# A change to a kernel

A Trainium2 kernel in Tile for eight cores. Each change is traced through the code before it is run; then its result is given, and at the end why.

## The reference

~~~python
import numpy as np
import jax
import jax.numpy as jnp
def _softmax(x, axis=-1):
    return jax.nn.softmax(x, axis=axis)
def _gelu(x):
    return jax.nn.gelu(x, approximate=True)
def _silu(x):
    return jax.nn.silu(x)
def _sigmoid(x):
    return jax.nn.sigmoid(x)
def _layernorm(x, axis=-1, eps=1e-05):
    m = jnp.mean(x, axis=axis, keepdims=True)
    v = jnp.var(x, axis=axis, keepdims=True)
    return (x - m) / jnp.sqrt(v + eps)
def _scatter_add(tgt, idx, src, axis=0):
    return tgt.at[idx].add(src)
def _segment_sum(src, seg, n):
    return jax.ops.segment_sum(src, seg, n)
kernel_name = 'mk_seq_postln_d1_jaxref_r4_31288a'
def setup_float32(seed: int=0):
    np.random.seed(seed)
    _w = jnp.asarray
    def _L0_attn_setup():
        import math
        import jax, jax.numpy as jnp
        import numpy as np
        B, S, D, H = (2, 512, 256, 16)
        HD = D // H
        LAMBDA_MAX = 0.5
        AMP_EPS = 1e-06
        def _amp_norm(t):
            a = jax.nn.softplus(t)
            return a / jnp.sqrt(jnp.mean(a * a, axis=-1, keepdims=True) + AMP_EPS)
        key = jax.random.key(0)
        ks = jax.random.split(key, 8)
        x = jax.random.normal(ks[0], (B, S, D), jnp.float32)
        w = lambda k, std: std * jax.random.normal(k, (D, D), jnp.float32)
        return {'x': x, 'Wq': w(ks[1], 0.02), 'Wk': w(ks[2], 0.02), 'Wv': w(ks[3], 0.02), 'Wo': w(ks[4], 0.02), 'Wqp': w(ks[5], 0.005), 'Wkp': w(ks[6], 0.005), 'lambda_raw': jnp.full((H,), float(np.arctanh(0.5)), jnp.float32)}
    _L0_attn_in = _L0_attn_setup()
    def _L0_ffn_setup():
        import jax, jax.numpy as jnp
        import numpy as np
        DIM = 256
        HID = 512
        OUT = 256
        NE = 8
        TOPK = 2
        def _xavier(key, shape):
            fan_in, fan_out = (shape[-2], shape[-1])
            lim = jnp.sqrt(6.0 / (fan_in + fan_out))
            return jax.random.uniform(key, shape, jnp.float32, -lim, lim)
        key = jax.random.key(0)
        ks = jax.random.split(key, 8)
        X = jax.random.normal(ks[0], (4, 256, DIM), jnp.float32)
        W1 = _xavier(ks[1], (NE, DIM, HID))
        W3 = _xavier(ks[2], (NE, DIM, HID))
        W2 = _xavier(ks[3], (NE, HID, OUT))
        b1 = jnp.zeros((NE, HID), jnp.float32)
        b3 = jnp.zeros((NE, HID), jnp.float32)
        b2 = jnp.zeros((NE, OUT), jnp.float32)
        Wg = _xavier(ks[4], (DIM, NE))
        bg = jnp.zeros((NE,), jnp.float32)
        Wf = _xavier(ks[5], (OUT, OUT))
        bf = jnp.zeros((OUT,), jnp.float32)
        return {'X': X, 'W1': W1, 'b1': b1, 'W3': W3, 'b3': b3, 'W2': W2, 'b2': b2, 'Wg': Wg, 'bg': bg, 'Wf': Wf, 'bf': bf}
    _L0_ffn_in = _L0_ffn_setup()
    _d = {'L0_attn_x': _L0_attn_in['x'], 'L0_attn_Wq': _L0_attn_in['Wq'], 'L0_attn_Wk': _L0_attn_in['Wk'], 'L0_attn_Wv': _L0_attn_in['Wv'], 'L0_attn_Wo': _L0_attn_in['Wo'], 'L0_attn_Wqp': _L0_attn_in['Wqp'], 'L0_attn_Wkp': _L0_attn_in['Wkp'], 'L0_attn_lambda_raw': _L0_attn_in['lambda_raw'], 'L0_ffn_W1': _L0_ffn_in['W1'], 'L0_ffn_b1': _L0_ffn_in['b1'], 'L0_ffn_W3': _L0_ffn_in['W3'], 'L0_ffn_b3': _L0_ffn_in['b3'], 'L0_ffn_W2': _L0_ffn_in['W2'], 'L0_ffn_b2': _L0_ffn_in['b2'], 'L0_ffn_Wg': _L0_ffn_in['Wg'], 'L0_ffn_bg': _L0_ffn_in['bg'], 'L0_ffn_Wf': _L0_ffn_in['Wf'], 'L0_ffn_bf': _L0_ffn_in['bf']}
    _x0 = _d['L0_attn_x']
    _d['L0_attn_x'] = jax.random.normal(jax.random.fold_in(jax.random.key(0), 1), (2, 2048, 256), dtype=_x0.dtype)
    del _x0
    return _d
def reference_float32(L0_attn_x, L0_attn_Wq, L0_attn_Wk, L0_attn_Wv, L0_attn_Wo, L0_attn_Wqp, L0_attn_Wkp, L0_attn_lambda_raw, L0_ffn_W1, L0_ffn_b1, L0_ffn_W3, L0_ffn_b3, L0_ffn_W2, L0_ffn_b2, L0_ffn_Wg, L0_ffn_bg, L0_ffn_Wf, L0_ffn_bf):
    def _L0_attn_ref(x, Wq, Wk, Wv, Wo, Wqp, Wkp, lambda_raw):
        import math
        import jax, jax.numpy as jnp
        import numpy as np
        B, S, D, H = (2, 512, 256, 16)
        HD = D // H
        LAMBDA_MAX = 0.5
        AMP_EPS = 1e-06
        def _amp_norm(t):
            a = jax.nn.softplus(t)
            return a / jnp.sqrt(jnp.mean(a * a, axis=-1, keepdims=True) + AMP_EPS)
        b, s, d = x.shape
        split = lambda t: t.reshape(b, s, H, HD)
        q = split(x @ Wq)
        k = split(x @ Wk)
        v = split(x @ Wv)
        scale = 1.0 / math.sqrt(HD)
        scores_dot = jnp.einsum('bihd,bjhd->bhij', q, k) * scale
        q_amp = _amp_norm(q)
        k_amp = _amp_norm(k)
        q_phi = math.pi * jnp.tanh(split(x @ Wqp))
        k_phi = math.pi * jnp.tanh(split(x @ Wkp))
        q_cos = q_amp * jnp.cos(q_phi)
        q_sin = q_amp * jnp.sin(q_phi)
        k_cos = k_amp * jnp.cos(k_phi)
        k_sin = k_amp * jnp.sin(k_phi)
        scores_phase = (jnp.einsum('bihd,bjhd->bhij', q_cos, k_cos) + jnp.einsum('bihd,bjhd->bhij', q_sin, k_sin)) * scale
        lam = (LAMBDA_MAX * jnp.tanh(lambda_raw))[None, :, None, None]
        scores = scores_dot + lam * scores_phase
        causal = jnp.tril(jnp.ones((s, s), bool))
        scores = jnp.where(causal[None, None], scores, -jnp.inf)
        attn = jax.nn.softmax(scores, axis=-1)
        out = jnp.einsum('bhij,bjhd->bihd', attn, v).reshape(b, s, d)
        return out @ Wo
    def _L0_ffn_ref(X, W1, b1, W3, b3, W2, b2, Wg, bg, Wf, bf):
        import jax, jax.numpy as jnp
        import numpy as np
        DIM = 256
        HID = 512
        OUT = 256
        NE = 8
        TOPK = 2
        def _xavier(key, shape):
            fan_in, fan_out = (shape[-2], shape[-1])
            lim = jnp.sqrt(6.0 / (fan_in + fan_out))
            return jax.random.uniform(key, shape, jnp.float32, -lim, lim)
        gating = jax.nn.softmax(X @ Wg + bg, axis=-1)
        top_k_indices = jnp.argsort(gating, axis=-1)[..., -TOPK:]
        h1 = jnp.einsum('bsd,edh->bseh', X, W1) + b1
        h3 = jnp.einsum('bsd,edh->bseh', X, W3) + b3
        h = jax.nn.silu(h1 * h3)
        expert_outputs = jnp.einsum('bseh,eho->bseo', h, W2) + b2
        topk_out = jnp.take_along_axis(expert_outputs, top_k_indices[..., None], axis=2)
        topk_w = jnp.take_along_axis(gating, top_k_indices, axis=-1)
        mixed = jnp.sum(topk_w[..., None] * topk_out, axis=2)
        return mixed @ Wf + bf
    x = L0_attn_x
    x = _layernorm(x + _L0_attn_ref(x, L0_attn_Wq, L0_attn_Wk, L0_attn_Wv, L0_attn_Wo, L0_attn_Wqp, L0_attn_Wkp, L0_attn_lambda_raw), axis=-1)
    x = _layernorm(x + _L0_ffn_ref(x, L0_ffn_W1, L0_ffn_b1, L0_ffn_W3, L0_ffn_b3, L0_ffn_W2, L0_ffn_b2, L0_ffn_Wg, L0_ffn_bg, L0_ffn_Wf, L0_ffn_bf), axis=-1)
    return x
_drawn_inputs = setup_float32
def setup_float32(seed=0):
    import zlib
    import numpy as np
    out = dict(_drawn_inputs(seed))
    spreads = {'L0_attn_lambda_raw': (0.5493061542510986, 0.6),
     'L0_ffn_b1': (0.0, 0.273),
     'L0_ffn_b3': (0.0, 0.275),
     'L0_ffn_b2': (0.0, 0.1),
     'L0_ffn_bg': (0.0, 0.1),
     'L0_ffn_bf': (0.0, 0.1)}
    factors = {'L0_attn_Wq': 8.0,
     'L0_attn_Wk': 8.0,
     'L0_attn_Wv': 5.633,
     'L0_attn_Wo': 5.587,
     'L0_attn_Wqp': 8.0,
     'L0_attn_Wkp': 8.0}
    for name, (base, spread) in spreads.items():
        noise = np.random.default_rng([zlib.crc32(name.encode()), seed]).standard_normal(out[name].shape)
        drawn = base * np.exp(spread * noise) if base else spread * noise
        out[name] = jnp.asarray(drawn.astype(out[name].dtype))
    for name, factor in factors.items():
        out[name] = (out[name] * factor).astype(out[name].dtype)
    return out
def setup_inputs():
    return {k: jnp.asarray(v).astype(jnp.bfloat16) for k, v in setup_float32(0).items()}
def reference(**inputs):
    out = reference_float32(**{k: v.astype(jnp.float32) for k, v in inputs.items()})
    return jax.tree.map(lambda v: v.astype(jnp.bfloat16), out)
~~~

## The kernel

This version passes the check below.

~~~python
import math
import concourse.bass as bass
import concourse.tile as tile
from concourse import mybir
FP32 = mybir.dt.float32
BF16 = mybir.dt.bfloat16
I32 = mybir.dt.int32
ACT = mybir.ActivationFunctionType
ALU = mybir.AluOpType
AX = mybir.AxisListType
N_CORES = 8
S = 2048
D = 256
NH = 4
NE = 8
HID = 512
SHIFT = 22.0
L_MIN = 1.0e-26
L_MAX = 1.0e30
FP16 = mybir.dt.float16
I16 = mybir.dt.int16
AMP_EPS = 1e-6
LN_EPS = 1e-5
GROUPS = [list(range(8))]
BLOCKS = [(0, 512), (512, 512), (1024, 512), (1536, 512)]
def input_shard_spec():
    col = (None, ("core_b", "hbm"))
    return {
        "L0_attn_Wq": col,
        "L0_attn_Wk": col,
        "L0_attn_Wv": col,
        "L0_attn_Wqp": col,
        "L0_attn_Wkp": col,
        "L0_attn_lambda_raw": (("core_b", "hbm"),),
    }
MAGIC = 1597463007.0
def rsqrt_newton(nc, pool, out, var, mul, eps, n, tag):
    v = pool.tile([128, n], FP32, tag="nv" + tag, name="nv" + tag)
    vh = pool.tile([128, n], FP32, tag="nh" + tag, name="nh" + tag)
    y = pool.tile([128, n], FP32, tag="ny" + tag, name="ny" + tag)
    a = pool.tile([128, n], FP32, tag="na" + tag, name="na" + tag)
    nc.vector.tensor_scalar(v[:], var, mul, eps, op0=ALU.mult, op1=ALU.add)
    nc.vector.tensor_scalar(y[:].bitcast(I32), v[:].bitcast(I32), -0.5, MAGIC, op0=ALU.mult, op1=ALU.add)
    nc.vector.tensor_scalar(vh[:], v[:], -0.5, None, op0=ALU.mult)
    for it in range(2):
        dst = out if it == 1 else y[:]
        nc.vector.tensor_tensor(a[:], y[:], y[:], ALU.mult)
        nc.vector.tensor_tensor(a[:], a[:], vh[:], ALU.mult)
        nc.vector.scalar_tensor_tensor(dst, a[:], 1.5, y[:], op0=ALU.add, op1=ALU.mult)
def ln_stats(nc, pool, x, eng, T):
    st = pool.tile([128, 6], FP32, tag="ln_st", name="ln_st")[0:T]
    mv = pool.tile([128, 2], FP32, tag="ln_mv", name="ln_mv")[0:T]
    v = pool.tile([128, 1], FP32, tag="ln_v", name="ln_v")[0:T]
    vh = pool.tile([128, 1], FP32, tag="ln_vh", name="ln_vh")[0:T]
    y = pool.tile([128, 3], FP32, tag="ln_y", name="ln_y")[0:T]
    nc.vector.bn_stats(st, x)
    nc.vector.bn_aggr(mv, st)
    eng.tensor_scalar(v, mv[:, 1:2], LN_EPS, None, op0=ALU.add)
    eng.tensor_scalar(y[:, 0:1].bitcast(I32), v.bitcast(I32), -0.5, MAGIC, op0=ALU.mult, op1=ALU.add)
    eng.tensor_scalar(vh, v, -0.5, None, op0=ALU.mult)
    for i in range(2):
        a = pool.tile([128, 1], FP32, tag=f"ln_a{i}", name="ln_a")[0:T]
        eng.tensor_scalar(a, y[:, i : i + 1], y[:, i : i + 1], vh, op0=ALU.mult, op1=ALU.mult)
        eng.tensor_scalar(y[:, i + 1 : i + 2], a, 1.5, y[:, i : i + 1], op0=ALU.add, op1=ALU.mult)
    return mv[:, 0:1], y[:, 2:3]
def kernel(tc, ins, outs):
    ET = mybir.EngineType
    with tc.manual_schedule(engines={ET.PE, ET.Activation, ET.DVE, ET.SP, ET.Pool}):
        _body(tc, ins, outs)
def _body(tc, ins, outs):
    nc = tc.nc
    out = outs[0]
    x = ins["L0_attn_x"]
    pid = nc.sync.partition_id()
    bidx = pid // 4
    ctx_pools = []
    def open_pool(cm):
        p = cm.__enter__()
        ctx_pools.append(cm)
        return p
    const = open_pool(tc.sbuf_pool(name="const", bufs=1))
    feat = open_pool(tc.sbuf_pool(name="feat", bufs=1))
    prep = open_pool(tc.sbuf_pool(name="prep", bufs=1))
    wts = open_pool(tc.sbuf_pool(name="wts", bufs=1))
    work = open_pool(tc.sbuf_pool(name="work", bufs=2))
    psS = open_pool(tc.psum_pool(name="psS", bufs=2))
    psO = open_pool(tc.psum_pool(name="psO", bufs=1))
    psR = open_pool(tc.psum_pool(name="psR", bufs=1))
    late, turn = [False], [0]
    def ring3(shape, dt, name):
        turn[0] = (turn[0] + 1) % 3
        return psR.tile(shape, dt, tag=("m", "h1", "h3")[turn[0]], name=name)
    def ring(shape, dt, name, tag="m"):
        if late[0]:
            return ring3(shape, dt, name)
        return psR.tile(shape, dt, tag=tag, name=name)
    def kview(a, p=128):
        return a[:, :].rearrange("(c p) n -> p c n", p=p)
    ident = const.tile([128, 128], FP32, name="ident")
    identb = const.tile([128, 128], BF16, name="identb")
    nc.gpsimd.memset(ident[:], 1.0)
    nc.gpsimd.affine_select(
        out=ident[:], in_=ident[:], pattern=[[-1, 128]], compare_op=ALU.is_equal,
        fill=0.0, base=0, channel_multiplier=1,
    )
    nc.scalar.preload_act_table(ACT.Softplus)
    xs = feat.tile([128, 16, D], BF16, tag="xs", name="xs")
    xv = x[bass.ds(bidx, 1), :, :].rearrange("o (n p) d -> p (o n) d", p=128)
    for c in range(4):
        nc.sync.dma_start(out=xs[:, 4 * c : 4 * c + 4, :], in_=xv[:, 4 * c : 4 * c + 4, :])
    wqk = const.tile([128, 2, 128], BF16, name="wqk")
    wph = const.tile([128, 2, 128], BF16, name="wph")
    wv = const.tile([128, 2, 64], BF16, name="wv")
    lamb = const.tile([128, 1], BF16, name="lamb")
    nc.scalar.dma_start(out=wqk[:, :, 0:64], in_=kview(ins["L0_attn_Wq"]))
    nc.scalar.dma_start(out=wqk[:, :, 64:128], in_=kview(ins["L0_attn_Wk"]))
    nc.scalar.dma_start(out=wph[:, :, 0:64], in_=kview(ins["L0_attn_Wqp"]))
    nc.scalar.dma_start(out=wph[:, :, 64:128], in_=kview(ins["L0_attn_Wkp"]))
    nc.scalar.dma_start(out=wv[:], in_=kview(ins["L0_attn_Wv"]))
    for h in range(NH):
        src = ins["L0_attn_lambda_raw"][h : h + 1].unsqueeze(0).broadcast_to([16, 1])
        nc.gpsimd.dma_start(out=lamb[16 * h : 16 * h + 16, :], in_=src)
    W13 = wts.tile([128, NE, 4, HID], BF16, name="W13")
    Wr = wts.tile([128, NE, HID], BF16, name="Wr")
    W2 = wts.tile([128, NE, 4, D], BF16, name="W2")
    def load13(e):
        nc.sync.dma_start(out=W13[0:64, e], in_=kview(ins["L0_ffn_W1"][e], 64))
        nc.sync.dma_start(out=W13[64:128, e], in_=kview(ins["L0_ffn_W3"][e], 64))
    def load2(e):
        nc.sync.dma_start(out=W2[:, e], in_=kview(ins["L0_ffn_W2"][e]))
    for lo, n in ((0, "L0_ffn_W1"), (64, "L0_ffn_W3")):
        nc.sync.dma_start(
            out=Wr[lo : lo + 64], in_=ins[n][:, 0, :].unsqueeze(0).broadcast_to([64, NE, HID])
        )
    Wo = wts.tile([128, 2, D], BF16, name="Wo")
    Wf = wts.tile([128, 2, D], BF16, name="Wf")
    Wg = wts.tile([128, 2, NE], BF16, name="Wg")
    Wgr = wts.tile([128, NE], BF16, name="Wgr")
    bg = wts.tile([1, NE], BF16, name="bg")
    Wgf = wts.tile([128, 2, NE], FP32, name="Wgf")
    b2T = wts.tile([128, 2, NE], BF16, name="b2T")
    b2f = wts.tile([NE, D], BF16, name="b2f")
    bfb = wts.tile([128, D], BF16, name="bfb")
    XR = wts.tile([128, len(BLOCKS), D], BF16, name="XR")
    nc.sync.dma_start(out=Wo[:], in_=kview(ins["L0_attn_Wo"]))
    nc.sync.dma_start(out=Wg[:], in_=kview(ins["L0_ffn_Wg"]))
    nc.sync.dma_start(out=Wgr[:], in_=ins["L0_ffn_Wg"][0:1, :].broadcast_to([128, NE]))
    nc.sync.dma_start(out=bg[:], in_=ins["L0_ffn_bg"][:].unsqueeze(0))
    nc.sync.dma_start(out=bfb[:], in_=ins["L0_ffn_bf"][:].unsqueeze(0).broadcast_to([128, D]))
    nc.sync.dma_start(out=Wf[:], in_=kview(ins["L0_ffn_Wf"]))
    with nc.allow_non_contiguous_dma("small bias load"):
        for kc in range(2):
            nc.sync.dma_start(
                out=b2T[:, kc, :], in_=ins["L0_ffn_b2"][:, 128 * kc : 128 * kc + 128].rearrange("e p -> p e")
            )
    def load_rows():
        for I, (q0, W) in enumerate(BLOCKS):
            n = W // 8
            for b in range(2):
                xr = x[b, q0 : q0 + W, :].rearrange("(k s a) d -> s a k d", s=8, a=16)
                nc.sync.dma_start(
                    out=XR[n * b : n * b + n, I, :],
                    in_=xr[bass.ds(pid, 1)].rearrange("o a k d -> (o a) k d"),
                )
    for e in range(4):
        load13(e)
    load2(0)
    halfpi = const.tile([128, 1], FP32, name="halfpi")
    nc.vector.memset(halfpi[:], math.pi / 2)
    scol = const.tile([128, 1], FP32, name="scol")
    nc.vector.memset(scol[0:64, :], 0.25)
    nc.vector.memset(scol[64:128, :], 1.0)
    lcol = const.tile([128, 1], FP32, name="lcol")
    nc.vector.memset(lcol[64:128, :], 1.0)
    nc.vector.tensor_copy(identb[:], ident[:])
    bo = const.tile([128, 8], BF16, name="bo")
    nc.gpsimd.memset(bo[:], 1.0)
    nc.gpsimd.affine_select(
        out=bo[:], in_=bo[:], pattern=[[-16, 8]], compare_op=ALU.is_ge,
        fill=0.0, base=0, channel_multiplier=1,
    )
    nc.gpsimd.affine_select(
        out=bo[:], in_=bo[:], pattern=[[16, 8]], compare_op=ALU.is_ge,
        fill=0.0, base=15, channel_multiplier=-1,
    )
    F = prep.tile([128, 4, S], BF16, name="F")
    SelW = prep.tile([128, 16, 8, 16], BF16, name="SelW")
    nc.gpsimd.memset(SelW[:], 1.0)
    nc.gpsimd.affine_select(
        out=SelW[:].rearrange("p k g d -> p (k g) d"), in_=SelW[:].rearrange("p k g d -> p (k g) d"),
        pattern=[[-1, 128], [0, 16]], compare_op=ALU.is_equal, fill=0.0, base=0, channel_multiplier=1,
    )
    V1 = feat.tile([128, 16, NH, 32], BF16, name="v1")
    nc.gpsimd.memset(V1[:], 0.0)
    nc.gpsimd.memset(V1[:, :, :, 0:1], 1.0)
    dmask = const.tile([128, 2, 128], BF16, name="dmask")
    nc.gpsimd.memset(dmask[:], 3.0e38)
    nc.gpsimd.affine_select(
        out=dmask[:], in_=dmask[:], pattern=[[0, 2], [1, 128]], compare_op=ALU.is_ge,
        fill=0.0, base=0, channel_multiplier=-1,
    )
    nc.gpsimd.memset(F[:, 3, :], 0.0)
    def sub(eng, e, k):
        eng.tensor_tensor(
            W13[:, e, 2 * k : 2 * k + 2], W13[:, e, 2 * k : 2 * k + 2],
            Wr[:, e, :].unsqueeze(1).broadcast_to([128, 2, HID]), ALU.subtract,
        )
    sub(nc.gpsimd, 1, 0)
    sub(nc.gpsimd, 1, 1)
    QF = [feat.tile([128, S], BF16, name=f"qf{p}") for p in range(2)]
    KF = [feat.tile([128, S], BF16, name=f"kf{p}") for p in range(2)]
    xT = prep.tile([128, 2, S], BF16, name="xT")
    amp = prep.tile([128, S], BF16, name="amp")
    sq = prep.tile([128, S], BF16, tag="sq", name="sq")
    th = prep.tile([128, S], FP16, name="th")
    ab = prep.tile([128, S], FP16, name="ab")
    an = prep.tile([128, S], BF16, name="an")
    H = [slice(0, 1024), slice(1024, 2048)]
    C = [slice(512 * c, 512 * c + 512) for c in range(4)]
    def proj(dst, w, c):
        for kc in range(2):
            nc.tensor.matmul(dst, lhsT=w[:, kc, :], rhs=xT[:, kc, C[c]], start=(kc == 0), stop=(kc == 1))
    def xpose(c):
        tp = ring3([128, 2, 4, 128], BF16, "tp")
        for kc in range(2):
            for n in range(4):
                nc.tensor.transpose(tp[:, kc, n, :], xs[:, 4 * c + n, 128 * kc : 128 * kc + 128], identb[:])
        nc.vector.tensor_copy(xT[:, :, C[c]].rearrange("p k (n t) -> p k n t", n=4), tp[:])
    pa = [psS.tile([128, 1024], FP32, tag="S", name="pa") for _ in range(2)]
    def proj_a(c):
        proj(pa[c // 2][:, 512 * (c % 2) : 512 * (c % 2) + 512], wqk, c)
    def proj_b(c):
        t = ring3([128, 512], FP32, "pb")
        proj(t[:], wph, c)
        nc.scalar.activation(th[:, C[c]], t[:], ACT.Tanh)
    def softplus(h):
        nc.scalar.activation(amp[:, H[h]], pa[h][:], ACT.Softplus)
        nc.vector.tensor_tensor(sq[:, H[h]], amp[:, H[h]], amp[:, H[h]], ALU.mult)
    def inv_rms():
        ss = ring3([128, 128], FP32, "ss")
        for k in range(16):
            nc.tensor.matmul(
                ss[:, 8 * k : 8 * k + 8], lhsT=sq[:, 128 * k : 128 * k + 128], rhs=bo[:], start=True, stop=True
            )
        rs = prep.tile([128, 128], FP32, name="rs")
        rsqrt_newton(nc, prep, rs[:], ss[:], 1.0 / 16.0, AMP_EPS, 128, "amp")
        return rs
    def spread(rs):
        rTp = ring3([128, 128], FP32, "rTp")
        nc.tensor.transpose(rTp[:], rs[:], ident[:])
        rT = prep.tile([128, 128], BF16, name="rT")
        nc.vector.tensor_copy(rT[:], rTp[:])
        return rT
    def norm_amp(c, rT):
        ps = ring3([128, 4, 128], FP32, "ps")
        for k in range(4):
            nc.tensor.matmul(
                ps[:, k, :], lhsT=SelW[:, 4 * c + k].rearrange("p g d -> p (g d)"), rhs=rT[:],
                start=True, stop=True,
            )
        nc.vector.scalar_tensor_tensor(
            an[:, C[c]], amp[:, C[c]], lcol[:, 0:1], ps[:].rearrange("p k t -> p (k t)"),
            op0=ALU.mult, op1=ALU.mult,
        )
    def values(g):
        tv = ring3([128, 8, 64], FP32, "tv")
        for n in range(8):
            for kc in range(2):
                nc.tensor.matmul(
                    tv[:, n, :], lhsT=xT[:, kc, 128 * (8 * g + n) : 128 * (8 * g + n) + 128],
                    rhs=wv[:, kc, :], start=(kc == 0), stop=(kc == 1),
                )
        nc.vector.tensor_copy(V1[:, 8 * g : 8 * g + 8, :, 1:17], tv[:].rearrange("p n (h d) -> p n h d", h=NH))
    def absval(r):
        nc.vector.tensor_scalar(ab[:, r].bitcast(I16), th[:, r].bitcast(I16), 0x7FFF, None, op0=ALU.bitwise_and)
    PI = 3.1415925
    def sincos(r):
        nc.scalar.activation(sn[:, r], th[:, r], ACT.Sin, scale=PI)
        nc.scalar.activation(cs[:, r], ab[:, r], ACT.Sin, scale=-PI, bias=halfpi[:, 0:1])
    def features(r):
        nc.vector.tensor_tensor(F[:, 2, r], sn[:, r], an[:, r], ALU.mult)
        nc.vector.tensor_tensor(F[:, 1, r], cs[:, r], an[:, r], ALU.mult)
        for p in range(2):
            nc.sync.dma_start(out=KF[p][:, r], in_=F[64 + 32 * p : 96 + 32 * p, :, r])
            nc.gpsimd.dma_start(out=QF[p][:, r], in_=F[32 * p : 32 * p + 32, :, r])
    xpose(0)
    xpose(1)
    proj_a(0)
    xpose(2)
    proj_a(1)
    softplus(0)
    xpose(3)
    proj_a(2)
    proj_a(3)
    nc.scalar.activation(F[:, 0, H[0]], pa[0][:], ACT.Copy, scale=scol[:, 0:1])
    softplus(1)
    proj_b(0)
    proj_b(1)
    rs = inv_rms()
    nc.vector.tensor_scalar(F[:, 0, H[1]], pa[1][:], scol[:, 0:1], None, op0=ALU.mult)
    proj_b(2)
    proj_b(3)
    nc.scalar.activation(lcol[0:64, :], lamb[0:64, :], ACT.Tanh)
    rT = spread(rs)
    sc = feat.tile([128, 2, S], BF16, tag="xs", name="sc")
    sn, cs = sc[:, 0], sc[:, 1]
    absval(H[0])
    nc.vector.tensor_scalar(lcol[0:64, :], lcol[0:64, :], 0.125, None, op0=ALU.mult)
    sincos(C[0])
    sincos(C[1])
    norm_amp(0, rT)
    features(C[0])
    norm_amp(1, rT)
    features(C[1])
    absval(H[1])
    sincos(H[1])
    nc.scalar.preload_act_table(ACT.Exp)
    values(0)
    load_rows()
    w_ready = set()
    def bias_rows(e):
        nc.sync.dma_start(out=W13[0:1, e, 0, :], in_=ins["L0_ffn_b1"][e : e + 1, :])
        nc.sync.dma_start(out=W13[64:65, e, 0, :], in_=ins["L0_ffn_b3"][e : e + 1, :])
        w_ready.add(e)
    def weight_prep():
        norm_amp(2, rT)
        norm_amp(3, rT)
        yield
        features(H[1])
        for e in range(1, 4):
            load2(e)
        for e in range(4, NE):
            load13(e)
            load2(e)
        yield
        values(1)
        nc.vector.tensor_tensor(
            Wgf[:], Wg[:], Wgr[:].unsqueeze(1).broadcast_to([128, 2, NE]), ALU.subtract
        )
        nc.vector.tensor_copy(Wgf[0:1, 0, :], bg[:])
        yield
        fp = ring([NE, D], FP32, "fp")
        for kc in range(2):
            nc.tensor.matmul(fp[:], lhsT=b2T[:, kc, :], rhs=Wf[:, kc, :], start=(kc == 0), stop=(kc == 1))
        nc.vector.tensor_scalar(b2f[:], fp[:], 2.0, None, op0=ALU.mult)
        for e in (0, 2, 3, 4, 5, 6, 7):
            for k in range(2):
                yield
                sub(nc.vector if e in (0, 2, 3, 5) else nc.gpsimd, e, k)
                if e > 3:
                    yield
            bias_rows(e)
            if e == 0:
                bias_rows(1)
    state = [dict() for _ in BLOCKS]
    shift = [-SHIFT]
    def score_unit(I, jb, pairs):
        q0, W = BLOCKS[I]
        n = len(pairs)
        w0 = max(0, 128 * jb - q0)
        Sc = psS.tile([128, 2, n, W], FP32, tag="S", name="Sc")
        for i, p in enumerate(pairs):
            for hh in range(2):
                r = slice(64 * hh, 64 * hh + 64)
                nc.tensor.matmul(
                    Sc[:, hh, i, w0:W], lhsT=KF[p][r, 128 * jb : 128 * jb + 128],
                    rhs=QF[p][r, q0 + w0 : q0 + W], start=True, stop=True,
                )
        P = work.tile([128, 2, n, W], BF16, tag="P", bufs=9, name="P")
        nc.scalar.activation(P[:, :, :, w0:W], Sc[:, :, :, w0:W], ACT.Exp, bias=shift[0])
        if 128 * jb >= q0:
            d = P[:, :, :, w0 : w0 + 128]
            nc.vector.tensor_tensor(
                d, d, dmask[:, 0, :].unsqueeze(1).unsqueeze(1).broadcast_to([128, 2, n, 128]), ALU.min
            )
        return (I, jb, pairs, w0, P)
    def value_units(units):
        for I, jb, pairs, w0, P in units:
            q0, W = BLOCKS[I]
            st = state[I]
            if "O" not in st:
                st["O"] = psO.tile([128, W], FP32, tag="O", name="O")
            for i, p in enumerate(pairs):
                for hh in range(2):
                    h = 2 * p + hh
                    nc.tensor.matmul(
                        st["O"][32 * h : 32 * h + 32, w0:W], lhsT=V1[:, jb, h, :], rhs=P[:, hh, i, w0:W],
                        start=(jb == 0), stop=(jb == (q0 + W) // 128 - 1), tile_position=(0, 32 * h),
                    )
    low = const.tile([128, len(BLOCKS)], FP32, name="low")
    lows = const.tile([1, 8], FP32, name="lows")
    flag = const.tile([1, 1], I32, name="flag")
    def watch(I, sums, rl):
        ok = work.tile([128, BLOCKS[I][1] // 128, NH], FP32, tag="x2", name="ok")
        nc.vector.scalar_tensor_tensor(ok[:], sums, L_MIN, rl[:], op0=ALU.is_ge, op1=ALU.mult)
        nc.vector.tensor_reduce(low[:, I : I + 1], ok[:], axis=AX.XY, op=ALU.min)
    def share_low():
        nb = len(BLOCKS)
        tl = ring([nb, 128], FP32, "tl")
        nc.tensor.transpose(tl[:], low[:], ident[:])
        l4 = work.tile([nb, 1], FP32, tag="sm", name="l4")
        nc.vector.tensor_reduce(l4[:], tl[:], axis=AX.X, op=ALU.min)
        yield
        yield
        t1 = ring([1, nb], FP32, "t1")
        nc.tensor.transpose(t1[:], l4[:], ident[0:nb, 0:nb])
        l1 = work.tile([1, 1], FP32, tag="rg", name="l1")
        nc.vector.tensor_reduce(l1[:], t1[:], axis=AX.X, op=ALU.min)
        yield
        yield
        yield
        yield
        with tc.collective(replica_groups=GROUPS, shared_outs=[lows[:]], sems=1) as cc:
            (sem,) = cc.sems
            inc = cc.remote_dma_broadcast_einops(
                lows[:].unsqueeze(2), l1[:], remote_sem=sem, repeat="R p f -> S p R f"
            )
            cc.wait_inc(sem, inc, acquire=[lows[:]])
        yield
        yield
        l1a = work.tile([1, 1], FP32, tag="nm", name="l1a")
        nc.vector.tensor_reduce(l1a[:], lows[:], axis=AX.X, op=ALU.min)
        nc.vector.tensor_scalar(flag[:], l1a[:], 1.0 / L_MAX, None, op0=ALU.is_lt)
    def subtract_max():
        NQ = S // 128
        Mx = work.tile([128, NH, NQ], FP32, tag="xn", name="Mx")
        mc = work.tile([128, 4], FP32, tag="x2", name="mc")
        cmask = work.tile([128, 128], FP32, tag="Osb", name="cmask")
        nc.gpsimd.memset(cmask[:], 3.0e38)
        nc.gpsimd.affine_select(
            out=cmask[:], in_=cmask[:], pattern=[[-1, 128]], compare_op=ALU.is_ge,
            fill=-3.0e38, base=0, channel_multiplier=1,
        )
        for h in range(NH):
            r = slice(64 * (h % 2), 64 * (h % 2) + 64)
            Q, K = QF[h // 2], KF[h // 2]
            for i in range(NQ):
                n = 128 * (i + 1)
                nch = (n + 511) // 512
                for c in range(nch):
                    w = min(512, n - 512 * c)
                    Sm = psS.tile([128, 512], FP32, tag="S", name="Sm")
                    nc.tensor.matmul(
                        Sm[:, 0:w], lhsT=Q[r, 128 * i : 128 * i + 128], rhs=K[r, 512 * c : 512 * c + w],
                        start=True, stop=True,
                    )
                    if c == nch - 1:
                        nc.vector.tensor_tensor(Sm[:, w - 128 : w], Sm[:, w - 128 : w], cmask[:], ALU.min)
                    nc.vector.tensor_reduce(mc[:, c : c + 1], Sm[:, 0:w], axis=AX.X, op=ALU.max)
                nc.vector.tensor_reduce(Mx[:, h, i : i + 1], mc[:, 0:nch], axis=AX.X, op=ALU.max)
        tm = ring([NH * NQ, 128], FP32, "tm")
        nc.tensor.transpose(tm[:], Mx[:].rearrange("p h i -> p (h i)"), ident[:])
        neg = work.tile([NH * NQ, 2, 128], BF16, tag="x1", name="neg")
        nc.vector.tensor_scalar(neg[:, 0], tm[:], -1.0, None, op0=ALU.mult)
        nc.vector.scalar_tensor_tensor(neg[:, 1], tm[:], -1.0, neg[:, 0], op0=ALU.mult, op1=ALU.subtract)
        ones = work.tile([1, S // 2], BF16, tag="P", bufs=9, name="ones")[:]
        nc.vector.memset(ones, 1.0)
        for h in range(NH):
            for k in range(2):
                row = 64 * (h % 2) + 4 * k + 3
                nc.sync.dma_start(out=QF[h // 2][row : row + 1, :], in_=neg[NQ * h : NQ * h + NQ, k, :])
                for c in range(2):
                    nc.sync.dma_start(out=KF[h // 2][row : row + 1, S // 2 * c : S // 2 * c + S // 2], in_=ones)
    def chain(I):
        q0, W = BLOCKS[I]
        nb = W // 128
        t = 16 * nb
        T = 2 * t
        st = state[I]
        Osb = work.tile([128, W], FP32, tag="Osb", name="Osb")
        nc.vector.tensor_copy(Osb[:], st["O"][:])
        yield
        Tp = ring([128, nb, NH, 32], FP32, "T")
        for k in range(nb):
            nc.tensor.transpose(
                Tp[:, k].rearrange("p h d -> p (h d)"), Osb[:, 128 * k : 128 * k + 128], ident[:]
            )
        rl = work.tile([128, nb, NH], FP32, tag="rl", name="rl")
        nc.vector.reciprocal(rl[:], Tp[:, :, :, 0])
        if shift[0] != 0.0:
            watch(I, Tp[:, :, :, 0], rl)
        On = work.tile([128, nb, NH, 16], BF16, tag="On", name="On")
        nc.vector.tensor_tensor(
            On[:], Tp[:, :, :, 1:17], rl[:].unsqueeze(3).broadcast_to([128, nb, NH, 16]), ALU.mult
        )
        rec = work.tile([t, 8, 64], BF16, tag="rec", name="rec")
        with tc.collective(replica_groups=GROUPS, shared_outs=[rec[:]], sems=1) as cc:
            (sem,) = cc.sems
            inc = cc.remote_dma_broadcast_einops(
                rec[:], On[:].rearrange("p k h d -> p k (h d)"), remote_sem=sem,
                rearrange="R (S a) b c -> S (a b) R c",
            )
            cc.wait_inc(sem, inc, acquire=[rec[:]])
        if I == len(BLOCKS) - 1 and shift[0] != 0.0:
            chains.append(share_low())
        for _ in range(7 if late[0] else 8):
            yield
        At = ring([128, 2, 2, t], BF16, "At")
        for kc in range(2):
            for b in range(2):
                nc.tensor.transpose(
                    At[:, kc, b, :],
                    rec[:, 4 * b + 2 * kc : 4 * b + 2 * kc + 2, :].rearrange("p r c -> p (r c)"),
                    identb[0:t, 0:t],
                )
        At_s = work.tile([128, 2, T], BF16, tag="At_s", name="At_s")
        nc.vector.tensor_copy(At_s[:].rearrange("p k (b t) -> p k b t", b=2), At[:])
        yield
        if not late[0]:
            yield
        ao = ring([T, D], FP32, "ao")
        for kc in range(2):
            nc.tensor.matmul(ao[:], lhsT=At_s[:, kc, :], rhs=Wo[:, kc, :], start=(kc == 0), stop=(kc == 1))
        x1 = work.tile([T, D], FP32, tag="x1", name="x1")
        nc.vector.tensor_tensor(x1[:], ao[:], XR[0:T, I, :], ALU.add)
        mean, rs = ln_stats(nc, work, x1[:], nc.gpsimd, T)
        for _ in range(4 if late[0] else 5):
            yield
        xn = work.tile([T, D], FP32, tag="xn", name="xn")
        nc.vector.tensor_scalar(xn[:], x1[:], mean, rs, op0=ALU.subtract, op1=ALU.mult)
        nc.vector.memset(xn[:, 0:1], 1.0)
        xm = work.tile([T, 4, 2, 64], BF16, tag="xm", name="xm")
        nc.vector.tensor_copy(
            xm[:], xn[:].rearrange("p (k d) -> p k d", k=4).unsqueeze(2).broadcast_to([T, 4, 2, 64])
        )
        xb = work.tile([T, D], FP32, tag="xb", bufs=3, name="xb")
        nc.gpsimd.tensor_scalar(xb[:], x1[:], mean, rs, op0=ALU.subtract, op1=ALU.mult)
        nc.gpsimd.tensor_add(xb[:], xb[:], bfb[0:T])
        st["xb"] = xb
        yield
        yield
        Xt = ring([128, 2, T], FP32, "Xt")
        for kc in range(2):
            nc.tensor.transpose(Xt[:, kc, :], xn[:, 128 * kc : 128 * kc + 128], ident[0:T, 0:T])
        Xb = ring([128, 4, T], BF16, "Xb")
        for kc in range(4):
            nc.tensor.transpose(Xb[:, kc, :], xm[:, kc].rearrange("p r d -> p (r d)"), identb[0:T, 0:T])
        xTf = work.tile([128, 2, T], FP32, tag="xTf", name="xTf")
        nc.vector.tensor_copy(xTf[:], Xt[:])
        xTb = work.tile([128, 4, T], BF16, tag="xTb", bufs=3, name="xTb")
        nc.vector.tensor_copy(xTb[:], Xb[:])
        st["xTb"] = xTb
        yield
        lgp = ring([T, NE], FP32, "lgp")
        for kc in range(2):
            nc.tensor.matmul(lgp[:], lhsT=xTf[:, kc, :], rhs=Wgf[:, kc, :], start=(kc == 0), stop=(kc == 1))
        lg = work.tile([T, NE], FP32, tag="lg", name="lg")
        nc.vector.tensor_copy(lg[:], lgp[:])
        m8 = work.tile([T, 8], FP32, tag="m8", name="m8")
        nc.vector.max(m8[:], lg[:])
        nm = work.tile([T, 1], FP32, tag="nm", name="nm")
        nc.vector.tensor_scalar(nm[:], m8[:, 0:1], -1.0, None, op0=ALU.mult)
        yield
        ex = work.tile([T, NE], FP32, tag="ex", name="ex")
        sm = work.tile([T, 1], FP32, tag="sm", name="sm")
        nc.scalar.activation(ex[:], lg[:], ACT.Exp, bias=nm[:, 0:1], accum_out=sm[:, 0:1])
        yield
        rg = work.tile([T, 1], FP32, tag="rg", name="rg")
        nc.vector.reciprocal(rg[:], sm[:])
        gk = work.tile([T, NE], FP32, tag="gk", name="gk")
        nc.vector.scalar_tensor_tensor(gk[:], lg[:], m8[:, 1:2], ex[:], op0=ALU.is_ge, op1=ALU.mult)
        g = work.tile([T, NE], FP32, tag="g", bufs=3, name="g")
        nc.vector.tensor_scalar(g[:], gk[:], rg[:, 0:1], 0.5, op0=ALU.mult, op1=ALU.mult)
        st["g"] = g
        yield
        yield
        gTp = ring([NE, T], FP32, "gTp")
        nc.tensor.transpose(gTp[:], g[:], ident[0:T, 0:T])
        gT = work.tile([NE, T], BF16, tag="gT", bufs=3, name="gT")
        nc.vector.tensor_copy(gT[:], gTp[:])
        st["gT"] = gT
    items = [(I, e) for I in range(len(BLOCKS)) for e in range(NE)]
    todo = list(items)
    def next_item():
        if todo:
            I, e = todo[0]
            if "xTb" in state[I] and e in w_ready:
                todo.pop(0)
                return dict(I=I, e=e, T=BLOCKS[I][1] // 4)
        return None
    def up_proj(it, quarters):
        T, e = it["T"], it["e"]
        if "h1p" not in it:
            if late[0]:
                h13 = psS.tile([128, 2, 512], FP32, tag="S", name="h13")
                it["h1p"], it["h3p"] = (
                    h13[:, i, 0 : 4 * T].rearrange("p (c t) -> p c t", c=4) for i in range(2)
                )
            else:
                it["h1p"] = ring([128, 4, T], FP32, "h1p", "h1")[:]
                it["h3p"] = ring([128, 4, T], FP32, "h3p", "h3")[:]
        xTb = state[it["I"]]["xTb"]
        for hc in quarters:
            for kc in range(4):
                for lo, hp in ((0, it["h1p"]), (64, it["h3p"])):
                    nc.tensor.matmul(
                        hp[:, hc], lhsT=W13[lo : lo + 64, e, kc, 128 * hc : 128 * hc + 128],
                        rhs=xTb[lo : lo + 64, kc, :], start=(kc == 0), stop=(kc == 3),
                    )
    def product(it):
        T = it["T"]
        h1s = work.tile([128, 4, T], BF16, tag="h1s", name="h1s")
        (nc.scalar.copy if late[0] else nc.vector.tensor_copy)(h1s[:], it["h1p"])
        z = work.tile([128, 4, T], BF16, tag="z", bufs=5, name="z")
        nc.vector.tensor_tensor(z[:], h1s[:], it["h3p"], ALU.mult)
        it["z"] = z
    def squash(it):
        t = work.tile([128, 4, it["T"]], BF16, tag="t", bufs=4, name="t")
        nc.scalar.activation(t[:], it["z"][:], ACT.Tanh, scale=0.5)
        it["t"] = t
    def gate_up(it):
        hh = work.tile([128, 4, it["T"]], BF16, tag="hh", bufs=5, name="hh")
        nc.vector.tensor_scalar(it["t"][:], it["t"][:], 1.0, None, op0=ALU.add)
        nc.gpsimd.tensor_tensor(hh[:], it["t"][:], it["z"][:], ALU.mult)
        it["hh"] = hh
    def down_proj(it):
        st, d, T = state[it["I"]], it["e"], it["T"]
        y = ring([T, D], FP32, "y")
        for hc in range(4):
            nc.tensor.matmul(y[:], lhsT=it["hh"][:, hc, :], rhs=W2[:, d, hc, :], start=(hc == 0), stop=(hc == 3))
        if d == 0:
            st["yacc"] = work.tile([T, D], FP32, tag="yacc", name="yacc")
            nc.vector.tensor_scalar(st["yacc"][:], y[:], st["g"][:, 0:1], None, op0=ALU.mult)
        else:
            nc.vector.scalar_tensor_tensor(
                st["yacc"][:], y[:], st["g"][:, d : d + 1], st["yacc"][:], op0=ALU.mult, op1=ALU.add
            )
        if d == NE - 1:
            chains.append(finish(it["I"]))
    def finish(I):
        q0, W = BLOCKS[I]
        t = W // 8
        T = 2 * t
        st = state[I]
        yacc, gT = st["yacc"], st["gT"]
        last = I == len(BLOCKS) - 1
        if not last:
            yield
        Yt = ring([128, 2, T], FP32, "Yt")
        for kc in range(2):
            nc.tensor.transpose(Yt[:, kc, :], yacc[:, 128 * kc : 128 * kc + 128], ident[0:T, 0:T])
        yT = work.tile([128, 2, T], BF16, tag="yT", name="yT")
        nc.vector.tensor_copy(yT[:], Yt[:])
        if not last:
            yield
        fo = ring([T, D], FP32, "fo")
        nc.tensor.matmul(fo[:], lhsT=gT[:], rhs=b2f[:], start=True, stop=False)
        for kc in range(2):
            nc.tensor.matmul(fo[:], lhsT=yT[:, kc, :], rhs=Wf[:, kc, :], start=False, stop=(kc == 1))
        x2 = work.tile([T, D], FP32, tag="x2", name="x2")
        nc.vector.tensor_tensor(x2[:], fo[:], st["xb"][:], ALU.add)
        mean, rs = ln_stats(nc, work, x2[:], nc.vector if last else nc.gpsimd, T)
        for _ in range(0 if last else 5):
            yield
        ob = work.tile([T, D], BF16, tag="ob", name="ob")
        nc.vector.tensor_scalar(ob[:], x2[:], mean, rs, op0=ALU.subtract, op1=ALU.mult)
        ev = feat.tile([T, 8, D], BF16, tag="xs", name="ev")
        with tc.collective(replica_groups=GROUPS, shared_outs=[ev[:]], sems=1) as cc:
            (sem,) = cc.sems
            inc = cc.remote_dma_broadcast_einops(ev[:], ob[:], remote_sem=sem, repeat="R p f -> S p R f")
            cc.wait_inc(sem, inc, acquire=[ev[:]])
        for b in range(2):
            ov = out[b, q0 : q0 + W, :].rearrange("(k s a) d -> a k s d", s=8, a=16)
            nc.sync.dma_start(out=ov, in_=ev[t * b : t * b + t])
    chains = [weight_prep()]
    def advance():
        for c in list(chains):
            if next(c, "end") == "end":
                chains.remove(c)
    units = []
    for I, (q0, W) in enumerate(BLOCKS):
        u = [
            (I, jb, pairs)
            for jb in range((q0 + W) // 128)
            for pairs in ([(0,), (1,)] if W == 512 else [(0, 1)])
        ]
        units.append([u[i : i + 4] for i in range(0, len(u), 4)])
    steps = [st for u in units for st in u]
    def attend():
        late[0] = False
        prev_units = []
        flight = []
        ahead = score_unit(*steps[0][0])
        for k, step in enumerate(steps + [[]]):
            cur = next_item() if step else None
            for f in flight:
                f["age"] += 1
            done = []
            n = len(step)
            for i, u in enumerate(step):
                done.append(score_unit(*u) if i else ahead)
                if cur:
                    up_proj(cur, ((), (0,), (1,), (2, 3))[i] if n == 4 else range(4 * i // n, 4 * (i + 1) // n))
                for f in flight:
                    if f["age"] == 1 and i == min(1, n - 1):
                        squash(f)
                    if f["age"] == 1 and i == min(2, n - 1):
                        gate_up(f)
                if i == n - 1 and cur:
                    product(cur)
                advance()
            value_units(prev_units)
            if k + 1 < len(steps):
                ahead = score_unit(*steps[k + 1][0])
            if prev_units and (not step or step[0][0] != prev_units[0][0]):
                chains.append(chain(prev_units[0][0]))
            if flight and flight[0]["age"] >= 2 and step:
                down_proj(flight.pop(0))
            if cur:
                cur["age"] = 0
                flight.append(cur)
            prev_units = done
        late[0] = True
        for f in flight:
            if "t" not in f:
                squash(f)
                gate_up(f)
            f["age"] += 1
        while todo or flight:
            it = next_item()
            if it is None and not flight:
                advance()
                continue
            for f in flight:
                f["age"] += 1
                if f["age"] == 2 and "hh" not in f:
                    gate_up(f)
            if it:
                it["age"] = 1
                up_proj(it, (0, 1))
                advance()
                up_proj(it, (2, 3))
                product(it)
                advance()
                squash(it)
                flight.append(it)
            else:
                advance()
            f = flight[0]
            if (f["age"] >= 4 or (it is None and f["age"] >= 3)) and "g" in state[f["I"]]:
                flight.pop(0)
                down_proj(f)
            advance()
        while chains:
            advance()
    attend()
    again = nc.values_load(flag[0:1, 0:1], min_val=0, max_val=1)
    with tc.If(again != 0):
        subtract_max()
        shift[0] = 0.0
        for st in state:
            st.clear()
        todo.extend(items)
        attend()
    for cm in reversed(ctx_pools):
        cm.__exit__(None, None, None)
~~~

## The check

Each version is built for the chip and then run in the instruction-level simulator with its race detector on. The run must end, and the outputs must be finite and agree with the reference within bounds. A version can fail by a data race, a semaphore race, a deadlock, NaN or inf, wrong values, a read of memory that it has not written, or a refusal by the build. The simulator fills memory that was never written with NaN and refuses most reads of bytes that still belong to an earlier tile. Tile gives a tile its slot at its first write; tiles of one tag take their slots in the order in which the code first writes them, while other ready work may be reordered; a deadlock over slots is found when the kernel is built. The race detector takes semaphore waits and drains, with what follows from them, as order. Queue order serves between TensorE's matmuls and transposes, except in the row-tile case below; on another engine it does not order a compute instruction's write after an earlier compute instruction's read, whatever the distance. It also counts as data races, when nothing orders them, two engines on one PSUM bank and 32-partition quadrant, reads included; two matmuls from different row tiles of one tiling mode into one bank and quadrant; and two Pool instructions in which different Q7 cores both read or both write the same 16 partitions, the cores being counted from each operand's start partition. A wait on an engine's compute instruction covers its earlier compute instructions. Most reads of SBUF or PSUM bytes last written under another tensor's name are refused, padding included.

## Change 1, to the kernel above

~~~diff
--- before.py
+++ after.py
@@ -14,7 +14,7 @@
 NH = 4
 NE = 8
 HID = 512
-SHIFT = 22.0
+SHIFT = 140.0
 L_MIN = 1.0e-26
 L_MAX = 1.0e30
 FP16 = mybir.dt.float16
~~~

### Trace

1. The diff has one hunk. `SHIFT = 22.0` becomes `SHIFT = 140.0`. It feeds `shift = [-SHIFT]`, the Exp bias in `score_unit`, and the `shift[0] != 0.0` tests in `chain`. No buffer, PSUM bank, semaphore, tag, shape or index changes.

2. Does the build see anything new? `nc.scalar.activation(P[...], Sc[...], ACT.Exp, bias=shift[0])` had immediate -22.0 and now has -140.0, the same operand kind. Both values are nonzero, so `watch` and `share_low` are traced as before in the first `attend()`. The instructions in the `tc.If` are the same ones too. No tile gains or loses a slot, so there is no new slot deadlock or space question. What can change is the data, and through `flag` whether the If body executes.

3. How large are the scores? x is standard normal. Wq has std 0.02*8 = 0.16, so q has std about 0.16*16 = 2.56, and k the same. The dot part over 16 dims times 0.25 has std about 2.56*2.56*4*0.25 = 6.6. The phase part is weighted by lam, which is below 0.5, and with unit-rms amplitudes it is at most about 4*0.5 = 2. Scores of 20 to 40 are thus rare extremes, and a typical one lies within 10 of zero.

4. What does Exp now give? In fp32 the least normal number is about exp(-87.3) and the least subnormal about exp(-103). A score of 5 gives exp(-135), which is 0. A nonzero Exp result in fp32 needs a score above about 37. With the old shift, exp(-17) is comfortably normal. Early causal rows have few keys: row 0 in block 0 has the single key 0 for every head, so its sum is exp(s00 - 140), which is 0 unless s00 exceeds 37, over five deviations.

5. First trip, `chain(0)`: V1 column 0 is 1, so `Tp[:, :, :, 0]` holds the sums, and row 0 holds 0. `nc.vector.reciprocal(rl[:], Tp[:, :, :, 0])` forms 1/0 = inf. Next `On` multiplies `Tp[:, :, :, 1:17]`, also 0 there, by `rl`: 0*inf = NaN. `rec`, `At_s`, `ao`, `x1` carry it onward. Middle and last blocks have more keys, but most rows have a maximum below 37, so the same happens there.

6. Does the safeguard repair this? `ok = (sums >= L_MIN) * rl`. For a sum of exactly 0 the comparison gives 0, and 0*inf is NaN rather than the 0 the guard intends. For a tiny normal sum such as 1e-35 it gives 0*1e35 = 0, the intended signal. So `ok` holds NaN mostly, with perhaps some zeros.

7. Where does that lead? `tensor_reduce(low, ok, op=ALU.min)` either propagates NaN or skips it; the Trainium skill does not say. If it propagates, `l1a` is NaN, `is_lt` against 1e-30 is false, `flag` is 0, the If is skipped, and the NaN already sent through `ev` remains in the output. If it skips NaN, any real zero from a row whose sum lies between 0 and 1e-26 gives flag 1.

8. Suppose flag is 1: would the second pass give finite outputs? `subtract_max` writes the row maxima, negated, into the spare rows 4k+3 of QF with ones in KF; `shift[0] = 0.0`; states are cleared and items requeued. Each row sum is then near or above 1, so `reciprocal` is finite, and every output block is overwritten by a finish with finite `ev`. `W13`, `b2f` and `V1` were not touched by the NaN. That route could end with right values, but the first pass has already produced inf in `rl` and NaN in `On`.

9. Semaphores and races: the collectives' `wait_inc` lines are unchanged, and numeric values do not move any wait apart from the If branch. Under flag 1, QF rewrites follow reads in tracked tiles. Nothing here outranks step 5.

10. The inf from `reciprocal` of an underflowed sum, and the NaN in `On`, occur on every schedule. The guard's product turns the zero sum into NaN instead of a trigger. A non-finite value on the way, and probably in the output, is the expected first failure. The residual chance of a pass rests on a NaN-skipping min together with tolerated first-pass NaN.

Verdict before the run: it produces NaN or inf (chance of passing: 14 in 100).

### Result

The version produced NaN or inf.

~~~text
concourse.bass_interp.WorkerFailure: Worker process crashed during simulation: 1 (exit code 1), 2 (exit code 1), 3 (exit code 1), 4 (exit code 1), 5 (exit code 1), 6 (exit code 1), 7 (exit code 1), 8 (exit code 1)
Worker 1 raised bass_rust.NonfiniteError: rl_561 has 2048 nonfinite elements, 100%
(The other workers' errors are in this exception's `raised`, and on stderr.)
~~~

## Trying a fix

Step 5 found it: `rl_561` is `rl` in `chain`, whose 128*4*4 = 2048 elements are all nonfinite, so every sum of that block underflowed. The reciprocal needs a floor at `L_MIN`, which keeps `SHIFT = 140.0` and lets `watch` yield 0 and select the existing second pass.

~~~diff
--- before.py
+++ after.py
@@ -477,5 +477,6 @@
             )
         rl = work.tile([128, nb, NH], FP32, tag="rl", name="rl")
-        nc.vector.reciprocal(rl[:], Tp[:, :, :, 0])
+        nc.vector.tensor_scalar(rl[:], Tp[:, :, :, 0], L_MIN, None, op0=ALU.max)
+        nc.vector.reciprocal(rl[:], rl[:])
         if shift[0] != 0.0:
             watch(I, Tp[:, :, :, 0], rl)
~~~

A zero sum now gives `rl` = 1e26, `On` = 0 and `ok` = 0, so `flag` becomes 1 on all cores and `subtract_max` restores sums near or above 1. No tile is added. The risk is the If body, which probably never ran at the old shift: a race or wrong value in it could show only now. Its instructions were already built, which favours a pass. Chance of passing: 76 in 100.

The patched version passed the check.

The patched version passed, though it was not run on a chip. The patch cures the fault: `rl` is at most about 1e26. It keeps `SHIFT = 140.0` and adds no order beyond its own data. The pass does not print `flag`. That the second pass ran is inferred, since zero `On` rows from the first should miss the bounds. What `SHIFT = 140.0` gives up, and the patch does not bring back, is a useful first pass: once a sum on any core lies below `L_MIN`, the whole first result is thrown away. No other place needs mending: the gate's sum `sm` contains exp(0) = 1.

## Why change 1 failed

The rule, from the code's arithmetic, is that a sum which can underflow must be kept invertible before it is inverted, for example by a floor or a smaller shift. `watch` runs after the reciprocal and multiplies by its result, so it can report a small sum but cannot undo an inf. In the passing kernel the same lines stood; `SHIFT = 22.0` kept the sums invertible. No run on a chip is printed. By fp32 arithmetic the first pass would form the same inf and NaN, and whether they stay in the output turns on how the min treats NaN and on whether `ok` holds any real zero.

The trace in hindsight. The forecast was right. Steps 4 and 5 decided it and hold: a score of 5 gives exp(-135), which is 0, and the reciprocal of a zero sum is inf. The numbers recount: 0.16 * 16 = 2.56; 2.56 * 2.56 * 4 * 0.25 is about 6.6; 140 - 103 = 37.

The result settles that the run stops at `rl`, before `On` or the flag matters. Step 5 had claimed less than a whole block: row 0 in block 0, and "most rows" in the later blocks. Step 7's handling of NaN by min stays open, because with the floor `ok` holds no NaN. The patched version's pass supports step 8's account of the second pass, from a clean flag and not from a NaN-skipping min; no value of `flag` was printed.

To carry over. When a fixed softmax shift changes, compare typical score minus shift with the fp32 exponent limit, and check whether the guard acts before the reciprocal or only multiplies its inf by zero.
